# A change to a kernel

A Trainium2 kernel in raw Bass. Each change is traced through the code before it is run; then its result is given, and at the end why.

## The inputs

From the reference program:

~~~python
kernel_name = 'mk_prb_d1_jaxref_r8_1df775'
_drawn_inputs = setup_inputs
def setup_inputs(seed: int=0):
    np.random.seed(seed)
    _w = jnp.asarray
    def _L0_attn_setup():
        import jax, jax.numpy as jnp
        import numpy as np
        B, T, D, H = (4, 256, 128, 16)
        HD = D // H
        EPS = 1e-05
        NEG = 10000000000.0
        key = jax.random.key(seed)
        k1, k2, k3 = jax.random.split(key, 3)
        return {'target': jax.random.normal(k1, (B, T, D), dtype=jnp.float32), 'w_qkv': jax.random.normal(k2, (D, 3 * D), dtype=jnp.float32) * 0.02, 'w_proj': jax.random.normal(k3, (D, D), dtype=jnp.float32) * (0.02 / np.sqrt(24.0)), 'b_proj': jnp.zeros((D,), dtype=jnp.float32), 'ln_gamma': jnp.ones((D,), dtype=jnp.float32), 'ln_beta': jnp.zeros((D,), dtype=jnp.float32)}
    _L0_attn_in = _L0_attn_setup()
    def _L0_ffn_setup():
        import jax, jax.numpy as jnp
        import numpy as np
        E, D, MULT, K = (8, 128, 4, 2)
        B, S = (4, 256)
        H = MULT * D
        key = jax.random.key(seed)
        k0, k1, k2, k3 = jax.random.split(key, 4)
        x = jax.random.normal(k0, (B, S, D), dtype=jnp.float32)
        Wr = jax.random.normal(k1, (E, D), dtype=jnp.float32) * D ** (-0.5)
        W1 = jax.random.normal(k2, (E, D, H), dtype=jnp.float32) * D ** (-0.5)
        b1 = jnp.zeros((E, H), dtype=jnp.float32)
        W2 = jax.random.normal(k3, (E, H, D), dtype=jnp.float32) * H ** (-0.5)
        b2 = jnp.zeros((E, D), dtype=jnp.float32)
        return {'x': x, 'Wr': Wr, 'W1': W1, 'b1': b1, 'W2': W2, 'b2': b2}
    _L0_ffn_in = _L0_ffn_setup()
    _d = {'L0_attn_target': _L0_attn_in['target'], 'L0_attn_w_qkv': _L0_attn_in['w_qkv'], 'L0_attn_w_proj': _L0_attn_in['w_proj'], 'L0_attn_b_proj': _L0_attn_in['b_proj'], 'L0_attn_ln_gamma': _L0_attn_in['ln_gamma'], 'L0_attn_ln_beta': _L0_attn_in['ln_beta'], 'L0_ffn_Wr': _L0_ffn_in['Wr'], 'L0_ffn_W1': _L0_ffn_in['W1'], 'L0_ffn_b1': _L0_ffn_in['b1'], 'L0_ffn_W2': _L0_ffn_in['W2'], 'L0_ffn_b2': _L0_ffn_in['b2']}
    _x0 = _d['L0_attn_target']
    _d['L0_attn_target'] = jax.random.normal(jax.random.fold_in(jax.random.key(seed), 1), (32, 256, 128), dtype=_x0.dtype)
    del _x0
    return _d
def setup_inputs(seed=0):
    import zlib
    import numpy as np
    out = dict(_drawn_inputs(seed))
    spreads = {'L0_attn_b_proj': (0.0, 0.1),
     'L0_attn_ln_gamma': (1.0, 0.2),
     'L0_attn_ln_beta': (0.0, 0.1),
     'L0_ffn_b1': (0.0, 0.544),
     'L0_ffn_b2': (0.0, 0.371)}
    factors = {'L0_attn_w_qkv': 8.0, 'L0_attn_w_proj': 8.0}
    for name, (base, spread) in spreads.items():
        noise = np.random.default_rng([zlib.crc32(name.encode()), seed]).standard_normal(out[name].shape)
        drawn = base * np.exp(spread * noise) if base else spread * noise
        out[name] = jnp.asarray(drawn.astype(out[name].dtype))
    for name, factor in factors.items():
        out[name] = (out[name] * factor).astype(out[name].dtype)
    return out
~~~

## The kernel

This version passes the check below. Parts that the changes do not touch are left out, as marked.

~~~python
from contextlib import ExitStack
import concourse.bass as bass
from concourse import mybir
F32 = mybir.dt.float32
F16 = mybir.dt.float16
BF16 = mybir.dt.bfloat16
I32 = mybir.dt.int32
U32 = mybir.dt.uint32
ALU = mybir.AluOpType
ACT = mybir.ActivationFunctionType
AX = mybir.AxisListType
P = 128
def attention_and_moe(nc, x, w_qkv, w_proj, b_proj, gamma, beta, w_router, w1, b1, w2, b2, out):
    B, T, D = x.shape
    E, _, HID = w1.shape
    H = 16
    HD = D // H
    QT = T // P
    NT = B * QT
    HC = HID // P
    G, J = 4, 4
    ROWS = P // J
    SHIFT_ROW = 3
    LN_EPS = 1e-5
    SCALE = 1.0 / HD ** 0.5
    SHIFT_UNIT = 64.0
    MASKED = 32768.0
    S = 2 * P
    NS = B * T * 2 // S + E
    SW = D + 5
    NOWHERE = float(1 << 29)
    CHUNKS = 4
    TC = NT // CHUNKS
    assert D == P and QT == 2 and HD == 8 and G * J == H and ROWS == 4 * HD
    ctx = ExitStack()
    with ctx:
        def sb(name, shape, dt=F32):
            return ctx.enter_context(nc.sbuf_tensor(name, shape, dt))
        def sem(name):
            return ctx.enter_context(nc.semaphore(name))
        qk_rows = nc.dram_tensor("qk_rows", [2, 2, P, 4, T], F16).ap()
        parts_dram = nc.dram_tensor("parts_dram", [2 * B * T + NS * S, D], F32).ap()
        x_slots = nc.dram_tensor("x_slots", [NS * S, SW], F32).ap()
# ... lines 44 to 84 left out
        mv2 = sb("mv2", [P, QT, 2])
        rstd2 = sb("rstd2", [P, QT])
        y2 = sb("y2", [P, QT, D])
        PIECES = E
# ... lines 89 to 109 left out
        BITS = (E - 1).bit_length()
        UNROLL = 8
        FIELDS = UNROLL + 2
        RUNS = NS // UNROLL + 1
        assert NS % UNROLL == 0 and FIELDS * BITS < 31
        padded_experts = sb("padded_experts", [P, UNROLL * RUNS + 2])
        packed = sb("packed", [P, 2, RUNS])
# ... lines 117 to 133 left out
        Y_BUFS, DEST_BUFS = 4, 8
# ... lines 135 to 138 left out
        LAST_CHUNKS, PART_BUFS = 8, 4
        LC = NT // LAST_CHUNKS
        parts = xn_rows[:, :, :].rearrange("p t d -> p (t d)")[:, 0:NT * D].rearrange("p (b t d) -> p b t d", b=PART_BUFS, d=2 * D)
        wide = [ctx.enter_context(nc.psum_tensor(f"wide{i}", [P, 1024], F32)) for i in range(2)]
        logits = wide[0][:, 0:NT * E].rearrange("p (t e) -> p t e", e=E)
        bank = {n: ctx.enter_context(nc.psum_tensor(f"bank_{n}", [P, 512], F32)) for n in ("maxA", "maxB", "head", "misc")}
# ... lines 145 to 178 left out
        mv2_ready = sem("mv2_ready")
        rstd2_ready = sem("rstd2_ready")
        y2_ready = sem("y2_ready")
        y2_scaled = sem("y2_scaled")
# ... lines 183 to 212 left out
        PROJECT, MAXIMA, SOFT, FINISH, LAST = range(5)
        SEND = FINISH
        STAGES = 5
        USES = [
            ("maxA", "m0", MAXIMA), ("maxB", "m1", MAXIMA),
            ("misc", "qk", PROJECT),
            ("head", "o1", FINISH), ("maxA", "m2", MAXIMA), ("maxB", "m3", MAXIMA),
            ("misc", "v", MAXIMA), ("maxA", "m4", MAXIMA), ("wide0", "s0", SOFT),
            ("maxB", "m5", MAXIMA), ("wide1", "s1", SOFT), ("misc", "oT0", FINISH),
            ("maxA", "m6", MAXIMA), ("maxB", "m7", MAXIMA), ("wide0", "s2", SOFT),
            ("misc", "oT1", FINISH), ("maxA", "m8", MAXIMA), ("maxB", "m9", MAXIMA),
            ("head", "onT", FINISH), ("wide1", "s3", SOFT), ("maxA", "m10", MAXIMA),
            ("wide0", "s4", SOFT), ("maxB", "m11", MAXIMA), ("misc", "proj", FINISH), ("wide1", "s5", SOFT),
            ("head", "o0", SOFT), ("misc", "shift", MAXIMA),
        ]
        LAST_AFTER, SUM_AFTER, SEND_AFTER = "m11", "s0", ("m0", "m0")
        TAIL = 24
        assert (TAIL - STAGES + 1) % 2 == 0
        SCORES = [(0, (0,)), (0, (1,)), (1, (0, 1)), (0, (2,)), (0, (3,)), (1, (2, 3))]
        def has(s, stage):
            return 0 <= s - stage < B if isinstance(s, int) else True
        def use(s, what):
            name = next(n for n, w, _ in USES if w == what)
            mine = [(w, h) for n, w, h in USES if n == name]
            at = [w for w, h in mine if has(s, h)].index(what)
            per_stage = [(h, sum(x == h for _, x in mine)) for h in range(STAGES)]
            if isinstance(s, int):
                return name, at + sum(n * min(max(s - h, 0), B) for h, n in per_stage)
            return name, s * len(mine) + (at - sum(n * h for h, n in per_stage))
        def buf(name):
            return wide[int(name[-1])] if name.startswith("wide") else bank[name]
        def room(eng, s, what):
            name, before = use(s, what)
            if not isinstance(before, int) or before > 0:
                eng.wait_ge(emptied[name], before)
            return buf(name), filled[name]
        def full(eng, s, what):
            name, before = use(s, what)
            eng.wait_ge(filled[name], before + 1)
            return buf(name), emptied[name]
        def made(eng, s, what):
            name, before = use(s, what)
            eng.wait_ge(emptied[name], before + 1)
        def later(eng, sem_, count, when):
            if when:
                eng.wait_ge(sem_, count)
        def beyond(s, n):
            return s > n if isinstance(s, int) else True
        def steps(eng, step, after=((), ()), first_tile=None, written_out=False, in_loop=STAGES - 1):
            experts = None
            first_whole = in_loop if not written_out else TAIL
            count = TAIL - first_whole
            for s in range(1, first_whole):
                step(s, s % 2)
                for other in after[s] if s < len(after) else ():
                    other()
            if count:
                with eng.Fori(0, count // 2) as i:
                    for k in range(2):
                        step(i * 2 + (first_whole + k), k)
            for s in range(first_whole + count, B + STAGES - 1):
                if s == B + 2 and first_tile:
                    experts = first_tile()
                step(s, s % 2)
            return experts
        def experts_of(eng, i):
            return eng.value_load(packed_i[0:1, 0, bass.ds(i, 1)], min_val=0, max_val=(1 << FIELDS * BITS) - 1)
        def expert_of(experts, k, back):
            return (experts >> BITS * (k + 2 - back)) & (E - 1)
        def tiles(eng, step, load=True, experts=None, begun=0):
            for s in range(begun, UNROLL):
                step(s, s, experts)
            with eng.Fori(0, NS // UNROLL - 1) as i:
                experts = experts_of(eng, i + 1) if load else None
                for k in range(UNROLL):
                    step(i * UNROLL + (UNROLL + k), k, experts)
            experts = experts_of(eng, NS // UNROLL) if load else None
            step(NS, 0, experts)
            step(NS + 1, 1, experts)
        def first(s):
            return s < NS if isinstance(s, int) else True
        def hides(s):
            return 1 <= s <= NS if isinstance(s, int) else True
        def pieces(s):
            if not isinstance(s, int):
                return ()
            return [i for i in range(PIECES) if s == TAIL + i + (i == PIECES - 1)]
        def sends(s, what):
            if s < TAIL:
                places = SEND_AFTER
                begin = 2 * (s - SEND)
            else:
                places = ("m0", "m0", "m0") if (s - TAIL) % 2 == 0 else SEND_AFTER
                begin = 2 * (TAIL - SEND) + (5 * (s - TAIL) + 1) // 2
            return [t for u, t in enumerate(range(begin, begin + len(places))) if places[u] == what and 0 <= t < NT]
        def part_of(i, low):
            w, at = 2 * (2 * i // PIECES) + low, 2 * HID * (i % (PIECES // 2))
            return w_parts[:, w, at:at + 2 * HID]
        def second(s):
            return s >= 2 if isinstance(s, int) else True
        GROUPS = NT // 4
        ACT_GROUPS = 13
        ROUTER_SCALE = 64.0
        BETA_PARTS = 8
        ROUTE_PICKED = 11
        EXPERTS_PACKED = 16
        ROUTE_DONE = 27
        ROUTE_WEIGHTS = 31
        MOMENTS = [(0, 8), (8, 16), (16, 24), (24, 40), (40, 56), (56, 64)]
        assert NT == 64
        EARLY_AFTER = 4
        TRANSPOSED = ("maxA", "maxB", "head")
        def transposed(g):
            return bank[TRANSPOSED[g % 3]]
        def part_of_group(g, w):
            return xnT16[:, 2 * g:2 * g + 2, w, :]
        def wait_normed(eng, g):
            if g < ACT_GROUPS:
                eng.wait_ge(normed_act, g + 1)
            else:
                eng.wait_ge(normed_dve, g - ACT_GROUPS + 1)
        block = ctx.enter_context(nc.Block())
        @block.sync
        def _(sp):
# ... lines 337 to 340 left out
            def load_piece(i):
                w = w1[2 * i:2 * i + 2].rearrange("e p h -> p e h") if i < PIECES // 2 else \
                    w2[2 * i - PIECES:2 * i + 2 - PIECES].rearrange("e (c p) d -> p (e c) d", p=P)
                sp.dma_start(piece[i % 2].rearrange("p (a b) -> p a b", b=w.shape[2]), w).then_inc(piece_loaded[i % 2], 16)
            def fill_slots(begin, end):
                xs = x_slots.rearrange("(c p r) d -> c p (r d)", c=16, p=P)
                for c in range(begin, end):
                    sp.dma_start(xs[c, :, :], fill[:, :, :].rearrange("p r d -> p (r d)")).then_inc(slots_filled, 16)
            def load_experts():
                with nc.allow_non_contiguous_dma(reason="biases by hidden unit, once"):
                    sp.dma_start(b1_all[:, :, :], b1.rearrange("e (c p) -> p e c", p=P)).then_inc(expert_weights, 16)
                sp.dma_start(b2_twice[:, :, :], b2.rearrange("(o e) d -> o e d", o=1).to_broadcast([2, E, D])).then_inc(expert_weights, 16)
                for i in range(2):
                    load_piece(i)
            def load_half(b, par, h):
                gs = slice(2 * h, 2 * h + 2)
                qr = qk_rows[par, 0, :, :, :].rearrange("(g j d) t q -> j (d t) g q", g=G, j=J)
                kr = qk_rows[par, 1, :, :, :].rearrange("(g jd) t q -> (jd t) g q", g=G)
                for j in range(J):
                    rows = slice(ROWS * j, ROWS * (j + 1))
                    sp.dma_start(q_diag[rows, par, gs, j, :], qr[j, :, gs, :]).then_inc(half_loaded[h], 16)
                sp.dma_start(k_cat[:, par, gs, :], kr[:, gs, :]).then_inc(half_loaded[h], 16)
            def step(s, par):
                for i in pieces(s):
                    if 1 <= i < PIECES - 1:
                        sp.wait_ge(piece_low, i)
                        load_piece(i + 1)
                if has(s, PROJECT):
                    made(sp, s, "qk")
                    sp.nop(nofuse=True)
                    sp.wait_ge(qk_high_ready, s + 1)
                    sp.nop(nofuse=True)
                    sp.dma_start(qk_rows[par, :, :, :, :].rearrange("c p t q -> p c (t q)"),
                                 split[:, :, :].rearrange("p (c t) q -> p c (t q)", c=2)).then_inc(rows_stored, 16)
                    if has(s, SOFT):
                        name, before = use(s, "s2")
                        sp.wait_ge(filled[name], before + 1)
                    sp.wait_ge(rows_stored, s * 16 + 16)
                    sp.nop(nofuse=True)
                    load_half(s, par, 0)
                    if has(s, SOFT):
                        name, before = use(s, "s5")
                        sp.wait_ge(filled[name], before + 1)
                        sp.nop(nofuse=True)
                    load_half(s, par, 1)
                if has(s, MAXIMA):
                    b = s - MAXIMA
                    made(sp, s, "shift")
                    sp.nop(nofuse=True)
                    for j in range(J):
                        row = ROWS * j + SHIFT_ROW
# ... lines 392 to 403 left out
            def tile(s, k, experts):
                quad = k % 4
                if not first(s):
                    return
                later(sp, xg_used, s * 2 - 6, beyond(s, 3))
                sp.nop(nofuse=True)
                sp.dma_start(xg[:, quad, :, :], x_slots[bass.ds(s * S, S), :].rearrange("(t p) d -> p t d", p=P)).then_inc(xg_loaded[quad], 16)
            tiles(sp, tile, load=False)
# ... lines 412 to 416 left out
                    sp.wait_ge(out_ready, c - PART_BUFS + 1)
                sp.dma_start(parts[:, c % PART_BUFS, :, :], both[:, LC * c:LC * (c + 1), :]).then_inc(parts_loaded[c % PART_BUFS], 16)
        @block.gpsimd
        def _(pool):
            pool.memset(head_edge[:, :], 0.0).then_inc(consts, 1)
            pool.memset(eps[:, :], LN_EPS).then_inc(consts, 1)
            pool.memset(padded_experts[:, :], 0.0).then_inc(consts, 1)
            pool.memset(split[:, :, :], 0.0).then_inc(consts, 1)
            pool.memset(ident[:, :], 0.0).then_inc(consts, 1)
            pool.memset(ident16[:, :], 0.0).then_inc(consts, 1)
            pool.memset(mask16[:, :], 0.0).then_inc(consts, 1)
            pool.memset(half[:, :], -0.5).then_inc(consts, 1)
            pool.memset(ones[:, :], 1.0).then_inc(consts, 1)
            pool.memset(ones16[:, :], 1.0).then_inc(consts, 1)
            pool.memset(one_rows[:, :], 1.0).then_inc(consts, 1)
            pool.memset(after16[:, :], 0.0).then_inc(consts, 1)
            pool.wait_ge(consts, 12)
            pool.affine_select(out=head_edge[:, :], in_=head_edge[:, :], compare_op=ALU.not_equal, fill=1.0, base=0,
                               pattern=[[-HD, H]], channel_multiplier=1).then_inc(consts, 1)
            pool.affine_select(out=ident[:, :], in_=ident[:, :], compare_op=ALU.not_equal, fill=1.0, base=0,
                               pattern=[[-1, P]], channel_multiplier=1).then_inc(consts, 1)
            pool.affine_select(out=ident16[:, :], in_=ident16[:, :], compare_op=ALU.not_equal, fill=MASKED, base=0,
                               pattern=[[-1, P]], channel_multiplier=1).then_inc(consts, 1)
            pool.affine_select(out=mask16[:, :], in_=mask16[:, :], compare_op=ALU.is_ge, fill=-MASKED, base=0,
                               pattern=[[-1, P]], channel_multiplier=1).then_inc(consts, 1)
            pool.affine_select(out=after16[:, :], in_=after16[:, :], compare_op=ALU.is_gt, fill=-1.0, base=0,
                               pattern=[[1, P]], channel_multiplier=-1).then_inc(consts, 1)
            pool.iota(order[:, :], pattern=[[-1, E]], base=E, channel_multiplier=0,
                      allow_small_or_imprecise_dtypes=True).then_inc(consts, 1)
            pool.iota(tile_start[:, :], pattern=[[S, NS]], base=0, channel_multiplier=0,
                      allow_small_or_imprecise_dtypes=True).then_inc(consts, 1)
            pool.iota(xn_rows[:, :, D + 1], pattern=[[2 * P, NT]], base=0, channel_multiplier=2,
                      allow_small_or_imprecise_dtypes=True).then_inc(consts, 1)
            pool.memset(xn_rows[:, :, D + 3], 1.0).then_inc(consts, 1)
            pool.iota(minus_row[:, :], pattern=[[0, 1]], base=0, channel_multiplier=-1,
                      allow_small_or_imprecise_dtypes=True).then_inc(consts, 1)
            pool.iota(spare_row[:, :], pattern=[[P, NS * 2]], base=2 * B * T, channel_multiplier=1,
                      allow_small_or_imprecise_dtypes=True).then_inc(consts, 1)
            pool.memset(fill[:, :, :], 0.0).then_inc(consts, 1)
            pool.wait_ge(consts, 24)
            pool.memset(fill[:, :, D + 1], NOWHERE).then_inc(fill_ready, 1)
            for c, (begin, end) in enumerate(MOMENTS):
                if c < 2:
                    pool.memset(q_diag[:, 0, 2 * c:2 * c + 2, :, :], 0.0).then_inc(consts, 1)
                pool.wait_ge(var_ready, c + 1)
                pool.tensor_tensor(rstd[:, begin:end], var[:, begin:end], half[:, 0:end - begin], ALU.pow).then_inc(rstd_ready, 1)
                if c == 1:
                    pool.wait_ge(w_high, 1)
                    pool.tensor_tensor(w16[:, 1, :], wqkv[:, :], w16[:, 0, :], ALU.subtract).then_inc(w_low, 1)
                elif c == 2:
                    pool.memset(q_diag[:, 1, :, :, :], 0.0).then_inc(consts, 1)
                elif c == 3:
                    pool.memset(v_aug[:, :, :, :, :], 0.0).then_inc(consts, 1)
                    pool.wait_ge(consts, 28)
                    pool.memset(v_aug[:, :, :, :, HD:HD + 1], 1.0).then_inc(consts, 1)
            pool.memset(goes_on[:, :, :], 1.0).then_inc(consts, 1)
            pool.wait_ge(consts, 30)
            pool.memset(goes_on[:, :, 0], 0.0).then_inc(consts, 1)
            def add_beta(begin, count):
                mine = x_all[:, begin:begin + count, :]
                pool.tensor_tensor(mine, mine, beta_bc[:, :].rearrange("p (o d) -> p o d", o=1).to_broadcast([P, count, D]),
                                   ALU.add).then_inc(res_ready if begin + count == NT // 2 else offset_ready, 1)
            wait_normed(pool, ACT_GROUPS - 1)
            wait_normed(pool, GROUPS - 1)
            pool.wait_ge(weights_loaded, 64)
            pool.wait_ge(route, ROUTE_PICKED + 1)
            for c in range(BETA_PARTS // 2):
                add_beta(NT // BETA_PARTS * c, NT // BETA_PARTS)
            def send_tile(t):
                for c in range(2):
                    pool.indirect_dma_start(out=x_slots, out_offset=bass.IndirectOffsetOnAxis(ap=slot_i[:, t, c:c + 1], axis=0),
                                            in_=xn_rows[:, t, :], in_offset=None).then_inc(sent[t % 2], 16)
            def mask(s, u):
                made(pool, s, f"s{u}")
                pool.nop(nofuse=True)
                n, width = (J, T) if SCORES[u][0] == 0 else (2 * J, P)
                part = probs[:, u, :].rearrange("p (j q) -> p j q", q=width)[:, :, 0:P]
                pool.affine_select(out=part, in_=part, compare_op=ALU.is_ge, fill=0.0, base=0,
                                   pattern=[[0, n], [1, P]], channel_multiplier=-1).then_inc(probs_ready, 1)
            def add_normed(b):
                pool.wait_ge(y2_scaled, b * QT + QT)
                mine = x_all[:, b * QT:(b + 1) * QT, :]
                pool.tensor_tensor(mine, mine, y2[:, :, :], ALU.add).then_inc(res_ready, 1)
            def powers(s):
                b = s - LAST
                pool.wait_ge(mv2_ready, b * 3 + 3)
                pool.tensor_tensor(rstd2[:, :], mv2[:, :, 1], half[:, 0:QT], ALU.pow).then_inc(rstd2_ready, 1)
            def sums(s):
                b = s - FINISH
                if has(s - 1, FINISH):
                    made(pool, s - 1, "proj")
                pool.tensor_tensor(xpb[:, :, :], xn_all[:, bass.ds(b * QT, QT), :],
                                   bproj_bc[:, :].rearrange("p (o d) -> p o d", o=1).to_broadcast([P, QT, D]), ALU.add).then_inc(xpb_ready, 1)
            def step(s, par):
                if isinstance(s, int) and s == SEND:
                    pool.wait_ge(slots_filled, 256)
                    pool.wait_ge(route, ROUTE_WEIGHTS)
                for _, what, stage_ in USES:
                    if what[0] == "s" and what != "shift" and has(s, SOFT):
                        mask(s, int(what[1:]))
                    for t in sends(s, what):
                        send_tile(t)
                    if what == "m0" and 5 <= s < 5 + B // 2:
                        add_beta(QT * (B // 2 + s - 5), QT)
                    if what == SUM_AFTER and has(s - 1, LAST):
                        add_normed(s - 1 - LAST)
                    if what == SUM_AFTER and has(s, LAST):
                        powers(s)
                    if what == SUM_AFTER and has(s, FINISH):
                        sums(s)
                if s == B + LAST - 1:
                    add_normed(s - LAST)
            steps(pool, step, written_out=True)
            def tile(s, k, experts):
                if second(s):
                    of = (k - 2) % DEST_BUFS
                    pool.wait_ge(y_ready, s * 2 - 2)
                    pool.nop(nofuse=True)
                    for t in range(2):
                        pool.indirect_dma_start(out=parts_dram, out_offset=bass.IndirectOffsetOnAxis(ap=dest[:, of, t:t + 1].bitcast(U32), axis=0),
                                                in_=y[:, of % Y_BUFS, t, :], in_offset=None).then_inc(placed[of], 16)
            tiles(pool, tile, load=False)
        @block.scalar
        def _(act):
            act.dma_start(wr[:, :], w_router).then_inc(router_loaded, 16)
            act.dma_start(wqkv[:, :], w_qkv).then_inc(qkv_loaded, 16)
            act.dma_start(wp[:, :], w_proj).then_inc(weights_loaded, 16)
            act.dma_start(bproj_bc[:, :], b_proj.rearrange("(o d) -> o d", o=1).to_broadcast([P, D])).then_inc(weights_loaded, 16)
            act.dma_start(gamma_bc[:, :], gamma.rearrange("(o d) -> o d", o=1).to_broadcast([P, D])).then_inc(weights_loaded, 16)
            act.dma_start(beta_bc[:, :], beta.rearrange("(o d) -> o d", o=1).to_broadcast([P, D])).then_inc(weights_loaded, 16)
            act.wait_ge(qkv_loaded, 16)
            act.activation(w16[:, 0, :], wqkv[:, :], ACT.Copy).then_inc(w_high, 1)
            act.wait_ge(wrT_filled, 1)
            act.activation(wr16[:, 0, :], bank["head"][:, 0:E], ACT.Copy, scale=ROUTER_SCALE).then_inc(wr_high, 1)
            def high_group(g):
                act.wait_ge(xnT_filled, g + 1)
                act.activation(part_of_group(g, 0), transposed(g)[:, :].rearrange("p (b q) -> p b q", b=2), ACT.Copy).then_inc(x_high, 1)
            def exp_of_logits():
                act.wait_ge(less_top, 2)
                act.activation(prob[:, :, :], prob[:, :, :], ACT.Exp, scale=1.0 / ROUTER_SCALE).then_inc(exp_router, 1)
                act.activation(top[:, 1, :], top[:, 1, :], ACT.Exp, scale=1.0 / ROUTER_SCALE).then_inc(exp_router, 1)
            def copy(s, what, dst, cols, rows=P, scale=1.0):
                ps, empty = full(act, s, what)
                act.activation(dst, ps[0:rows, 0:cols], ACT.Copy, scale=scale).then_inc(empty, 1)
            def exp(s, u):
                ps, empty = full(act, s, f"s{u}")
                act.activation(probs[:, u, :], ps[:, :], ACT.Exp, scale=SCALE).then_inc(empty, 1)
            def high_piece(i):
                act.wait_ge(piece_loaded[i % 2], 16 * (i // 2 + 1))
                act.activation(part_of(i, 0), piece[i % 2], ACT.Copy).then_inc(piece_high, 1)
            def step(s, par):
                for _, what, stage_ in USES:
                    if not has(s, stage_):
                        pass
                    elif what == "qk":
                        ps, _ = full(act, s, what)
                        later(act, rows_stored, s * 16, beyond(s, 0))
                        act.activation(split[:, 0:5:4, :], ps[:, :].rearrange("p (c q) -> p c q", c=2), ACT.Copy).then_inc(qk_hi_ready, 1)
                    elif what == "v":
                        ps, empty = full(act, s, what)
                        act.activation(v_aug[:, 1 - par, :, :, 0:HD],
                                       ps[:, 0:QT * D].rearrange("p (t h d) -> p t h d", t=QT, h=H), ACT.Copy).then_inc(empty, 1)
                        for i in pieces(s):
                            high_piece(i)
                    elif what in ("o0", "o1"):
                        ps, empty = full(act, s, what)
                        half_ = int(what[1:])
                        act.activation(o_T[:, 2 * half_:2 * half_ + 2, :], ps[:, :], ACT.Copy).then_inc(empty, 1)
                    elif what == "onT":
                        copy(s, what, o_nT[:, :], T)
                    elif what == "shift":
                        copy(s, what, shift_T[:, :], T, rows=H, scale=1.0 / SHIFT_UNIT)
                    elif what[0] == "s":
                        exp(s, int(what[1:]))
                if has(s, LAST):
                    b = s - LAST
                    act.wait_ge(rstd2_ready, b * 1 + 1)
                    act.wait_ge(y2_ready, b * QT + (QT + 1))
                    for t in range(QT):
                        act.activation(y2[:, t, :], y2[:, t, :], ACT.Copy, scale=rstd2[:, t:t + 1]).then_inc(y2_scaled, 1)
            def hidden(s, par, e, half_):
                act.wait_ge(h_filled, s * 2 + (half_ + 1))
                for c in range(HC // 2 * half_, HC // 2 * (half_ + 1)):
                    act.activation(hT[:, par, c, :], wide[par][:, S * c:S * (c + 1)], ACT.Gelu,
                                   bias=b1_all[:, bass.ds(e, 1), c:c + 1].rearrange("p a b -> p (a b)")).then_inc(h_ready, 1)
            def high_hidden(s, par, half_):
                cs = slice(HC // 2 * half_, HC // 2 * (half_ + 1))
                act.wait_ge(h_ready, s * HC + HC // 2 * (half_ + 1))
                act.activation(hT_parts[:, par, 0, cs, :], hT[:, par, cs, :], ACT.Copy).then_inc(h_high, 1)
            def tile(s, k, experts):
                quad = k % 4
                par = quad % 2
                if hides(s):
                    hidden(s - 1, 1 - par, expert_of(experts, k, 1), 0)
                if first(s):
                    act.wait_ge(xg_T_filled, s + 1)
                    act.activation(xgT[:, par, 0, :], bank[("maxA", "misc")[par]][:, 0:S], ACT.Copy).then_inc(xg_T_high, 1)
                if hides(s):
                    high_hidden(s - 1, 1 - par, 0)
                    hidden(s - 1, 1 - par, expert_of(experts, k, 1), 1)
                if second(s):
                    of = (k - 2) % DEST_BUFS
                    before = (k - 2 - Y_BUFS) % DEST_BUFS
                    later(act, placed[before], (s - k) * 4 + (32 if k >= 2 + Y_BUFS else 0), beyond(s, 1 + Y_BUFS))
                    act.wait_ge(xg_used, s * 2 - 2)
                    act.wait_ge(y_filled, s - 1)
                    for t in range(2):
                        act.activation(y[:, of % Y_BUFS, t, :], bank[("head", "maxB")[par]][:, D * t:D * (t + 1)], ACT.Copy,
                                       scale=chosen[:, of, t, 0:1]).then_inc(y_ready, 1)
            def first_tile():
                act.wait_ge(expert_weights, 32)
                act.wait_ge(packing, EXPERTS_PACKED)
                experts = experts_of(act, 0)
                tile(0, 0, experts)
                return experts
# ... lines 632 to 651 left out
        def _(dve):
            V = nc.vector
# ... lines 654 to 658 left out
            def normalise_group(g):
                for t in range(4 * g, 4 * g + 4):
                    ins = V.tensor_scalar(xn_all[:, t, :], x_all[:, t, :], mean[:, t:t + 1], rstd[:, t:t + 1], ALU.subtract, ALU.mult)
                ins.then_inc(normed_dve, 1)
            def low_group(g):
                dve.wait_ge(x_high, g + 1)
                V.tensor_tensor(part_of_group(g, 1), transposed(g)[:, :].rearrange("p (b q) -> p b q", b=2), part_of_group(g, 0),
                                ALU.subtract).then_inc(x_low, 1)
            def low_router():
                dve.wait_ge(wr_high, 1)
                V.scalar_tensor_tensor(out=wr16[:, 1, :], in0=bank["head"][:, 0:E], scalar=ROUTER_SCALE, in1=wr16[:, 0, :],
                                       op0=ALU.mult, op1=ALU.subtract).then_inc(wr_low, 1)
            def tiles_moments(begin, end):
                for t in range(begin, end):
                    if t % 8 == 0:
                        dve.wait_ge(x_loaded[t // 8], 16)
                    V.bn_stats(stats[:, t, :], x_all[:, t, :]).then_inc(prep, 1)
# ... lines 676 to 695 left out
            def offsets(c):
                cols = slice(*MOMENTS[c])
                dve.wait_ge(rstd_ready, c + 1)
                V.scalar_tensor_tensor(out=offset[:, cols], in0=mean[:, cols], scalar=-0.5, in1=rstd[:, cols],
                                       op0=ALU.mult, op1=ALU.mult).then_inc(moments_ready, 1)
            route_count = 0
            def then(ins):
                nonlocal route_count
                route_count += 1
                ins.then_inc(route, 1)
                dve.wait_ge(route, route_count)
            def over_experts(a):
                return a.rearrange("p (t o) -> p t o", o=1).to_broadcast([P, NT, E])
            def over_tiles(a, n_):
                return a.rearrange("p (o e) -> p o e", o=1).to_broadcast([P, n_, E])
# ... lines 711 to 727 left out
                nonlocal route_count
                V.tensor_tensor(prob[:, :, :], logits[:, :, :], over_experts(top[:, 0, :]), ALU.subtract).then_inc(less_top, 1)
                V.tensor_tensor(top[:, 1, :], top[:, 1, :], top[:, 0, :], ALU.subtract).then_inc(less_top, 1)
                dve.wait_ge(route_counts, 1)
                total = wide[1][:, 512:1024]
                then(V.tensor_reduce(padded[:, :], total.rearrange("p (e t) -> p e t", e=E), axis=AX.X, op=ALU.add))
                then(V.tensor_scalar(padded_i[:, :], padded[:, :], float(S - 1), None, ALU.add))
                then(V.tensor_scalar(padded_i[:, :], padded_i[:, :], S.bit_length() - 1, None, ALU.logical_shift_right))
                then(V.tensor_scalar(padded[:, :], padded_i[:, :], float(S), None, ALU.mult))
                then(V.tensor_tensor_scan(ends[:, :], ones[:, 0:E], padded[:, :], 0.0, ALU.mult, ALU.add))
                then(V.tensor_tensor(padded[:, :], ends[:, :], padded[:, :], ALU.subtract))
                first_tile_total = total.rearrange("p (e t) -> p e t", e=E)[:, :, 0]
                then(V.tensor_tensor(first_tile_total, first_tile_total, padded[:, :], ALU.add))
                dve.wait_ge(consts, 31)
                then(V.tensor_tensor_scan(place_by_expert[:, :, :].rearrange("p e t -> p (e t)"), goes_on[:, :, :].rearrange("p e t -> p (e t)"), total, 0.0,
                                          ALU.mult, ALU.add))
                then(V.tensor_tensor(rank[:, :, :], wide[1][:, 0:512].rearrange("p (t e) -> p t e", e=E),
                                     place_by_expert[:, :, :].rearrange("p e t -> p t e"), ALU.add))
                for c in range(2):
                    V.tensor_tensor((others, place)[c][:, :, :], pick16[:, c, :, :], rank[:, :, :], ALU.mult).then_inc(route, 1)
                    route_count += 1
                for c in range(2):
                    dve.wait_ge(route, route_count - 1)
                    V.tensor_reduce(slot[:, c, :], (others, place)[c][:, :, :], axis=AX.X, op=ALU.add).then_inc(route, 1)
                    route_count += 1
                for c in range(2):
                    dve.wait_ge(route, route_count - 1)
                    then(V.tensor_copy(slot_i[:, :, c], slot[:, c, :]))
                assert route_count == ROUTE_DONE, route_count
            def weights():
                nonlocal route_count
                dve.wait_ge(exp_router, 2)
                then(V.tensor_reduce(red[:, :], prob[:, :, :], axis=AX.X, op=ALU.add))
                V.tensor_scalar(xn_rows[:, :, D + 4], best[:, 0, :], -1.0, float(E), ALU.mult, ALU.add).then_inc(route, 1)
                route_count += 1
                then(V.reciprocal(xn_rows[:, :, D], red[:, :]))
                then(V.scalar_tensor_tensor(out=xn_rows[:, :, D + 2], in0=top[:, 1, :], scalar=-1.0, in1=xn_rows[:, :, D],
                                            op0=ALU.add, op1=ALU.mult))
                assert route_count == ROUTE_WEIGHTS, route_count
            packing_count = 0
            def then_pack(ins):
                nonlocal packing_count
                packing_count += 1
                ins.then_inc(packing, 1)
                dve.wait_ge(packing, packing_count)
            def pack_experts(part):
                if part == 0:
                    dve.wait_ge(slots_filled, 256)
                    then_pack(V.tensor_tensor(past[:, :, :], tile_start[:, :].rearrange("p (t o) -> p t o", o=1).to_broadcast([P, NS, E]),
                                              over_tiles(ends[:, :], NS), ALU.is_ge))
                    then_pack(V.tensor_reduce(expert[:, :], past[:, :, :], axis=AX.X, op=ALU.add))
                    then_pack(V.tensor_scalar(padded_experts[:, 2:2 + NS], expert[:, :], float(E - 1), None, ALU.min))
                for j in (range(0, 0), range(0, 4), range(4, 8), range(8, FIELDS))[part]:
                    u, place = divmod(j, FIELDS // 2)
                    field = padded_experts[:, j:j + UNROLL * (RUNS - 1) + 1:UNROLL]
                    if place == 0:
                        then_pack(V.tensor_copy(packed[:, u, :], field))
                    else:
                        then_pack(V.scalar_tensor_tensor(out=packed[:, u, :], in0=field, scalar=float(1 << BITS * place), in1=packed[:, u, :],
                                                    op0=ALU.mult, op1=ALU.add))
                if part == 3:
                    then_pack(V.tensor_copy(packed_i[:, :, :], packed[:, :, :]))
                    then_pack(V.tensor_scalar(packed_i[:, 1, :], packed_i[:, 1, :], BITS * FIELDS // 2, None, ALU.logical_shift_left))
                    then_pack(V.tensor_tensor(packed_i[:, 0, :], packed_i[:, 0, :], packed_i[:, 1, :], ALU.bitwise_or))
                    assert packing_count == EXPERTS_PACKED, packing_count
            FAR = 1e38
            def maximum(s, m):
                ps, empty = full(dve, s, f"m{m}")
                g, u = divmod(m, 3)
                if u == 0:
                    dst, nh = shift[:, 0, :, g], 4
                else:
                    dst, nh = shift[:, 1, 2 * (u - 1):2 * u, g], 2
                V.tensor_reduce(dst, ps[:, :].rearrange("p (j k) -> p j k", j=nh), axis=AX.X, op=ALU.max,
                                negate=True).then_inc(empty, 1)
            def normalise(s, t):
                ps, empty = full(dve, s, f"oT{t}")
                heads = ps[:, :].rearrange("p (h r) -> p h r", r=ROWS)
                V.reciprocal(rden[:, :], heads[:, :, HD]).then_inc(rden_ready, 1)
                dve.wait_ge(rden_ready, (s - FINISH) * 2 + (t + 1))
                V.tensor_tensor(o_n[:, t, :, :], heads[:, :, 0:HD],
                                rden[:, :].rearrange("p (h o) -> p h o", o=1).to_broadcast([P, H, HD]), ALU.mult).then_inc(empty, 1)
            def low_parts(s):
                ps, empty = full(dve, s, "qk")
                dve.wait_ge(qk_hi_ready, s + 1)
                V.tensor_tensor(split[:, 2:6:3, :], ps[:, :].rearrange("p (c q) -> p c q", c=2),
                                split[:, 0:5:4, :], ALU.subtract).then_inc(empty, 1)
                V.tensor_copy(split[:, 1:7:5, :], split[:, 0:5:4, :]).then_inc(qk_high_ready, 1)
            def add_and_measure(s):
                b = s - FINISH
                ps, empty = full(dve, s, "proj")
                dve.wait_ge(xpb_ready, b * 1 + 1)
                if has(s, LAST):
                    dve.wait_ge(y2_ready, (s - LAST) * QT + (QT + 1))
                V.tensor_tensor(x2[:, :, :], ps[:, 0:QT * D].rearrange("p (t d) -> p t d", t=QT), xpb[:, :, :], ALU.add).then_inc(empty, 1)
                made(dve, s, "proj")
                for t in range(QT):
                    V.bn_stats(st2[:, t, :], x2[:, t, :]).then_inc(st2_ready, 1)
                dve.wait_ge(st2_ready, b * 2 + 2)
                dve.nop(nofuse=True)
                for t in range(QT):
                    V.bn_aggr(mv2[:, t, :], st2[:, t, :]).then_inc(mv2_ready, 1)
                dve.wait_ge(mv2_ready, b * 3 + 2)
                V.tensor_scalar(mv2[:, :, 1], mv2[:, :, 1], LN_EPS, None, ALU.add).then_inc(mv2_ready, 1)
            def last(s):
                b = s - LAST
                dve.wait_ge(res_ready, b * 1 + 1)
                for t in range(QT):
                    V.scalar_tensor_tensor(out=y2[:, t, :], in0=x2[:, t, :], scalar=mv2[:, t, 0:1], in1=gamma_bc[:, :],
                                           op0=ALU.subtract, op1=ALU.mult).then_inc(y2_ready, 1)
            def step(s, par):
                for _, what, stage_ in USES:
                    if not has(s, stage_):
                        pass
                    elif what[0] == "m":
                        maximum(s, int(what[1:]))
                    elif what == "qk":
                        low_parts(s)
                    elif what[:2] == "oT":
                        normalise(s, int(what[2:]))
                        if what == "oT1" and isinstance(s, int) and s == B + 1:
                            split_b2()
                    elif what == "proj":
                        add_and_measure(s)
                        for i in pieces(s) if isinstance(s, int) else ():
                            low_piece(i)
                    if what == LAST_AFTER and has(s, LAST):
                        last(s)
                if isinstance(s, int) and s == SOFT:
                    weights()
                if isinstance(s, int) and FINISH < s <= FINISH + 4:
                    pack_experts(s - FINISH - 1)
            def low_piece(i):
                dve.wait_ge(piece_high, i + 1)
                V.tensor_tensor(part_of(i, 1), piece[i % 2], part_of(i, 0), ALU.subtract).then_inc(piece_low, 1)
            def split_b2():
                dve.wait_ge(rows_stored, 16 * B)
                dve.wait_ge(expert_weights, 32)
                V.memset(b2_parts[:, :, :], 0.0).then_inc(b2_ready, 1)
                V.tensor_copy(b2_high[0:2, :, :], b2_twice[:, :, :]).then_inc(b2_ready, 1)
                dve.wait_ge(b2_ready, 2)
                V.scalar_tensor_tensor(out=b2_parts[0:2, :, :], in0=b2_high[0:2, :, :], scalar=minus_row[:, :], in1=b2_twice[:, :, :],
                                       op0=ALU.mult, op1=ALU.add).then_inc(b2_ready, 1)
            def low_hidden(s, par, half_):
                cs = slice(HC // 2 * half_, HC // 2 * (half_ + 1))
                if half_ == 0:
                    dve.wait_ge(h_high, s + 1)
                else:
                    dve.wait_ge(h_ready, s * HC + HC)
                    V.tensor_copy(hT_parts[:, par, 0, cs, :], hT[:, par, cs, :]).then_inc(h_high_2, 1)
                    dve.wait_ge(h_high_2, s + 1)
                V.tensor_tensor(hT_parts[:, par, 1, cs, :], hT[:, par, cs, :], hT_parts[:, par, 0, cs, :],
                                ALU.subtract).then_inc(h_parts_ready, 1)
            def tile(s, k, experts):
                quad = k % 4
                par = quad % 2
                if first(s):
                    dve.wait_ge(xg_loaded[quad], (s - quad) * 4 + 16)
                    V.scalar_tensor_tensor(out=chosen[:, k, :, :], in0=xg[:, quad, :, D + 4:D + 5].to_broadcast([P, 2, 2]),
                                           scalar=padded_experts[:, bass.ds(s + 2, 1)], in1=xg[:, quad, :, D + 2:D + 4],
                                           op0=ALU.not_equal, op1=ALU.mult).then_inc(choosing, 1)
                    dve.wait_ge(choosing, s + 1)
                    V.tensor_tensor(chosen[:, k, :, :], chosen[:, k, :, :], xg[:, quad, :, D:D + 2], ALU.add).then_inc(xg_used, 1)
                    dve.wait_ge(xg_T_high, s + 1)
                    V.tensor_tensor(xgT[:, par, 1, :], bank[("maxA", "misc")[par]][:, 0:S], xgT[:, par, 0, :], ALU.subtract).then_inc(xg_T_ready, 1)
                    later(dve, placed[k], (s - k) * 4, beyond(s, DEST_BUFS - 1))
                    dve.wait_ge(xg_used, s * 2 + 1)
                    V.tensor_tensor(dest[:, k, :], chosen[:, k, :, 1], spare_row[:, bass.ds(s * 2, 2)], ALU.min).then_inc(xg_used, 1)
                if hides(s):
                    low_hidden(s - 1, 1 - par, 0)
                    low_hidden(s - 1, 1 - par, 1)
            def half_of_mean(c):
                nonlocal prep_count
                V.tensor_scalar(mean[:, 4 * c:], mean[:, 4 * c:], 0.5, None, ALU.mult).then_inc(prep, 1)
                prep_count += 1
                dve.wait_ge(prep, prep_count)
            tiles_moments(0, 8)
            moments(0)
            tiles_moments(8, 12)
            offsets(0)
            tiles_moments(12, 16)
            moments(1)
            tiles_moments(16, 20)
            offsets(1)
            low_router()
            tiles_moments(20, 24)
            moments(2)
            tiles_moments(24, 28)
            low_group(0)
            offsets(2)
            tiles_moments(28, 32)
            low_group(1)
            tiles_moments(32, 40)
            moments(3)
            low_group(2)
            tiles_moments(40, 48)
            offsets(3)
            low_group(3)
            tiles_moments(48, 56)
            moments(4)
            low_group(4)
# ... lines 929 to 942 left out
            picks()
            steps(dve, step, in_loop=FINISH + 5, after=((), (places,)), first_tile=lambda: tile(0, 0, None))
            tiles(dve, tile, load=False, begun=1)
            dve.wait_ge(res_ready, B + 1)
# ... lines 947 to 955 left out
        def _(pe):
            M = nc.tensor.matmul
# ... lines 958 to 960 left out
            PRODUCTS = ((0, 0), (0, 1), (1, 0))
            def router(g):
                pe.wait_ge(x_low, g + 1)
                for t in range(4 * g, 4 * g + 4):
                    for n_, (xp, wp_) in enumerate(PRODUCTS):
                        last = M(logits[:, t, :], xnT16[:, t // 2, xp, P * (t % 2):P * (t % 2 + 1)], wr16[:, wp_, :],
                                 start=(n_ == 0), stop=(n_ == 2), skip_group_check=True)
                if g == GROUPS - 1:
                    last.then_inc(logits_filled, 1)
            def count_picks():
                pe.wait_ge(route, ROUTE_PICKED + 1)
                for n_, (counting, order_) in enumerate(((after16, "p t e -> p (t e)"), (ones16, "p t e -> p e t"))):
                    for c in range(2):
                        last = M(wide[1][:, 512 * n_:512 * (n_ + 1)], counting[:, :], pick16[:, c, :, :].rearrange(order_),
                                 start=(c == 0), stop=(c == 1))
                last.then_inc(route_counts, 1)
            def step(s, par):
# ... lines 978 to 1018 left out
                def project_qk():
                    ps, fill_ = room(pe, s, "qk")
                    for c in range(2):
                        for n_, (wp_, xp) in enumerate(PRODUCTS):
                            last = M(ps[:, T * c:T * (c + 1)], w16[:, wp_, D * c:D * (c + 1)],
                                     xnT16[:, bass.ds(s, 1), xp, :].rearrange("p a q -> p (a q)"), start=(n_ == 0), stop=(n_ == 2))
                    last.then_inc(fill_, 1)
                def project_v():
                    ps, fill_ = room(pe, s, "v")
                    for t in range(QT):
                        for n_, (xp, wp_) in enumerate(PRODUCTS):
                            last = M(ps[:, D * t:D * (t + 1)], xnT16[:, bass.ds(s - 1, 1), xp, P * t:P * (t + 1)].rearrange("p a q -> p (a q)"),
                                     w16[:, wp_, 2 * D:3 * D], start=(n_ == 0), stop=(n_ == 2))
                    last.then_inc(fill_, 1)
                def transpose_sums(t):
                    ps, fill_ = room(pe, s, f"oT{t}")
                    if t == 0:
                        made(pe, s, "o1")
                    for g in range(G):
                        last = nc.tensor.transpose(ps[:, P * g:P * (g + 1)], o_T[:, g, P * t:P * (t + 1)], ident[:, :])
                    last.then_inc(fill_, 1)
                def transpose_shifts():
                    made(pe, s, "m10")
                    made(pe, s, "m11")
                    ps, fill_ = room(pe, s, "shift")
                    for t in range(QT):
                        last = nc.tensor.transpose(ps[0:H, P * t:P * (t + 1)],
                                                   shift[:, t, :, :].rearrange("p j g -> p (j g)"), ident[:, :])
                    last.then_inc(fill_, 1)
                def transpose_normed():
                    made(pe, s, "oT1")
                    ps, fill_ = room(pe, s, "onT")
                    for t in range(QT):
                        last = nc.tensor.transpose(ps[:, P * t:P * (t + 1)], o_n[:, t, :, :].rearrange("p h d -> p (h d)"), ident[:, :])
                    last.then_inc(fill_, 1)
                def project_out():
                    made(pe, s, "onT")
                    ps, fill_ = room(pe, s, "proj")
                    for t in range(QT):
                        last = M(ps[:, D * t:D * (t + 1)], o_nT[:, P * t:P * (t + 1)], wp[:, :], start=True, stop=True)
                    last.then_inc(fill_, 1)
                for _, what, stage_ in USES:
                    if not has(s, stage_):
                        continue
                    if what == "o1":
                        values(1, 1 - par, (s - FINISH) * 6 + 6)
                    elif what == "o0":
                        made(pe, s - 1, "v")
                        values(0, par, b * 6 + 3)
                    elif what[0] == "m":
                        if what in ("m0", "m6"):
                            pe.wait_ge(half_loaded[what == "m6"], (s - MAXIMA) * 80 + 80)
                        maxima(int(what[1:]))
                    elif what[0] == "s" and what != "shift":
                        if what == "s0":
                            if isinstance(s, int) and s == SOFT:
                                pe.wait_ge(route, ROUTE_DONE)
                            pe.wait_ge(shift_loaded, b * (16 * J) + 16 * J)
# ... lines 1077 to 1082 left out
            def all_emptied(names):
                for name in names:
                    pe.wait_ge(emptied[name], B * sum(n == name for n, _, _ in USES))
            def tile(s, k, experts):
# ... lines 1087 to 1095 left out
                if second(s):
# ... lines 1097 to 1101 left out
                    for c in range(HC):
                        if c % 2 == 0:
                            pe.wait_ge(h_parts_ready, s * 2 + (c // 2 - 3))
                        for t in range(2):
                            for n_, (hp, wp_) in enumerate(PRODUCTS):
                                last = M(results[:, D * t:D * (t + 1)], hT_parts[:, par, hp, c, P * t:P * (t + 1)],
                                         w2_parts[:, wp_, bass.ds(e_2, 1), c, :].rearrange("p a d -> p (a d)"),
                                         start=False, stop=(c == HC - 1 and n_ == 2), skip_group_check=True)
                    last.then_inc(y_filled, 1)
                if first(s):
# ... lines 1112 to 1118 left out
            def first_tile():
                all_emptied(("maxA", "wide0"))
                pe.wait_ge(piece_low, PIECES)
                pe.wait_ge(b2_ready, 3)
                pe.wait_ge(packing, EXPERTS_PACKED)
                experts = experts_of(pe, 0)
                tile(0, 0, experts)
                return experts
# ... lines 1127 to 1147 left out
_INS = {
# ... lines 1149 to 1152 left out
def kernel(**inputs):
# ... lines 1154 to 1158 left out
    for name, short in _INS.items():
        a = np.ascontiguousarray(inputs[name])
        arrays[f"in_{short}"] = a
        args[short] = nc.dram_tensor(f"in_{short}", a.shape, mybir.dt.from_np(a.dtype), kind="ExternalInput").ap()
    out = nc.dram_tensor("out_0", inputs["L0_attn_target"].shape, F32, kind="ExternalOutput").ap()
# ... lines 1164 to 1167 left out
~~~

## The check

Each version is built for the chip and then run in the instruction-level simulator with its race detector on. The run must end, and the outputs must be finite and agree with the reference within bounds. A version can fail by a data race, a semaphore race, a deadlock, NaN or inf, wrong values, a read of memory that it has not written, or a refusal by the build. The simulator fills memory that was never written with NaN and refuses most reads of bytes that still belong to an earlier tile.

## Change 1, to the kernel above

~~~diff
--- before.py
+++ after.py
@@ -514,6 +514,8 @@
                 for _, what, stage_ in USES:
                     if what[0] == "s" and what != "shift" and has(s, SOFT):
                         mask(s, int(what[1:]))
+                    if what == "m0" and has(s, FINISH):
+                        sums(s)
                     for t in sends(s, what):
                         send_tile(t)
                     if what == "m0" and 5 <= s < 5 + B // 2:
@@ -522,8 +524,6 @@
                         add_normed(s - 1 - LAST)
                     if what == SUM_AFTER and has(s, LAST):
                         powers(s)
-                    if what == SUM_AFTER and has(s, FINISH):
-                        sums(s)
                 if s == B + LAST - 1:
                     add_normed(s - LAST)
             steps(pool, step, written_out=True)
~~~

### Trace

1. The diff, hunk by hunk.
- Hunk 1 adds `if what == "m0" and has(s, FINISH): sums(s)` in the GpSimd `step`, before the `send_tile` loop. It touches `xpb` (written), `xn_all` and `bproj_bc` (read), `xpb_ready` (incremented) and `emptied["misc"]` (waited through `made(pool, s - 1, "proj")`).
- Hunk 2 removes the same call at `SUM_AFTER` ("s0"), where it followed `mask(s, 0)`, `add_normed` and `powers`.

2. Shapes. `assert NT == 64` with QT = 2 gives B = 32. FINISH = 3, LAST = 4. With `written_out=True`, `first_whole` = 24 and `count` = 0, so s runs as an integer from 1 to 35. `sums` runs for s = 3..34 with b = 0..31, once a step as before. `xpb_ready` reaches b+1, matching `dve.wait_ge(xpb_ready, b * 1 + 1)`. Engine and operands are unchanged and lie in SBUF.

3. New order at "m0" in step s: `sums(s)`, the sends, then `add_beta` for 5 <= s < 21. At "s0": `mask(s, 0)`, `add_normed(s - 5)`, `powers(s)`. No wait is deleted; the "proj" wait comes earlier, and `sums` loses the cover of the waits in `mask(s, 0)`, `add_normed` and `powers`.

4. Can `xpb` be overwritten while VectorE still reads it? The reader is `V.tensor_tensor(x2, ps, xpb, ALU.add).then_inc(empty, 1)` in `add_and_measure(s - 1)`. The misc uses are qk, v, oT0, oT1, proj, shift. For s = 4, `use(3, "proj")` gives at = 4, plus qk 3, MAXIMA 2×2 = 4, FINISH 0, so 11, and the wait is `emptied >= 12`. Counting: step 0 has 1 use, steps 1 and 2 have 3 each, total 7; proj is the fifth of step 3, the twelfth. The wait is that reader's completion. For s = 34: step 33 has oT0, oT1, proj, at = 2, plus 32 + 64 + 3×30 = 188, wait 189. The hazard is closed by `made(pool, s - 1, "proj")`. At s = 3 `has(2, FINISH)` is false and no earlier reader exists.

5. Is the previous write of `xpb` ordered? `sums(s - 1)` increments `xpb_ready`, VectorE waits for it, reads, increments `emptied`, and `sums(s)` waits for that. The chain is whole.

6. Are the inputs written before s = 3? `wait_normed(pool, 12)` and `wait_normed(pool, 15)` wait for `normed_act >= 13` and `normed_dve >= 3`, all 16 groups of `xn_all`. `pool.wait_ge(weights_loaded, 64)` counts all four DMAs, `bproj_bc` among them. Both precede `steps`.

7. Can the earlier wait deadlock? Proj of step s−1 on VectorE needs `xpb_ready` from `sums(s - 1)`, issued in GpSimd step s−1. It needs TensorE's chain from "o1" of step s−1, whose values rest on masks of step s−2. It needs `y2_ready` from `last`, which waits for `res_ready` from `add_normed` at "s0" of GpSimd step s−1. Everything lies in earlier GpSimd steps. Between "m0" and "s0" the sends and `add_beta` now sit behind the wait, and at "s0" so do `mask(s, 0)`, `add_normed(s - 5)` and `powers(s)`. Slot readers start in `first_tile` at s = 34 or later, and sends end at step 32 (begin = 42 + (5×8+1)//2 = 62, tiles 62 and 63). `add_beta` increments `res_ready` only when begin + count = 32, in the preamble; in the steps begin is 32 or more. The readers of `offset_ready` are not among the printed waits. No cycle appears.

8. Can `xpb_ready` overshoot a wait? Increment b+1 comes after `emptied` of proj s−1, which follows VectorE's wait for value b. Each increment is thus ordered after the previous wait, and the wait for b+1 can be met by one increment only.

9. Neighbours on GpSimd. The Trainium skill, "GPSIMD Engine Reference", states that consecutive Pool instructions are no barrier between the Q7 cores. Before `sums(s)` stands `mask(s - 1, 5)` on `probs`; after it `send_tile` reads `xn_rows` and `slot_i`, and `add_beta` updates `x_all`. None names `xpb`. The allocation of `xpb` and `xn_all` (lines 44 to 84) is left out, so aliasing is not shown. If `xn_all` views `xn_rows`, both accesses are reads.

10. Did the old place order anything downstream? `mask(s, 1)` onward followed the proj wait and still does. `xpb_ready` formerly followed `add_normed(s - 5)` and `powers(s)`. `add_and_measure(s)` rewrites `mv2`, which `powers(s)` reads. Is that still ordered? On VectorE "m11" precedes "proj", so `last(s)` runs first and waits for `res_ready >= b + 1`, b = s−4. That count is the preamble's one plus `add_normed(0..s-5)`. `add_normed(s - 5)` is issued before `powers(s)`, so it does not cover it.

11. Following it. For s = 4: `powers(4)` reads `mv2[:, :, 1]` and increments `rstd2_ready`, waited only by ScalarE at the end of its step 4. `add_and_measure(4)` writes `mv2` with `bn_aggr` after waiting for filled proj, `xpb_ready >= 2`, `y2_ready`, `emptied`, `st2_ready`. `xpb_ready` = 2 is now raised before `powers(4)`. Proj on TensorE follows "o1" (probs count 12, masks of step 3), "onT" and maxima; "o0", which needs masks issued after `powers(4)`, comes after proj. ScalarE's scaling follows its `onT` copy. No printed line orders `bn_aggr` after `powers(4)`.

12. Weighing. `xpb` is safe, no deadlock shows, and counts hold. The write of `mv2` in step 4 is unordered against the GpSimd read in `powers(4)`, and this repeats each step. TensorE's `scores` and `values` waits are left out. The forecast is a data race on `mv2`.

Verdict before the run: it fails with a data race (chance of passing: 10 in 100).

### Result

The version failed with a data race.

~~~text
RaceCondition: Single-core race (core 0)
WRITE(mv2) without proper synchronization with prior op READ(mv2) which is Pool instruction #72, but this WRITE is only synchronized with Pool instructions through #66.
Prior Instruction I-811 :  PL TensorTensor wait:S[mv2_ready]>=3 out=[dt.float32@rstd2_set:[[2, 128], [1, 2]]] in=[dt.float32@mv2_set+1:[[4, 128], [2, 2]], dt.float32@half_set:[[16, 128], [1, 2]]] op=AluOpType.pow  update:S[rstd2_ready]++1
Current Instruction I-3976 : DVE BNStatsAggregate out=[dt.float32@mv2_set:[[4, 128], [1, 2]]] in=[dt.float32@st2_set:[[12, 128], [1, 6]]]  update:S[mv2_ready]++1
~~~

## Trying a fix

Steps 10 to 12 found this fault: I-811, the `pow` in `powers(4)` that waits for `mv2_ready>=3`, reads `mv2`, and I-3976 is `bn_aggr` in `add_and_measure`, ordered with Pool through #66 only, not #72. VectorE needs a wait on `rstd2_ready` before `bn_aggr`.

~~~diff
--- before.py
+++ after.py
@@ -824,4 +824,6 @@
                 for t in range(QT):
                     V.bn_stats(st2[:, t, :], x2[:, t, :]).then_inc(st2_ready, 1)
+                if has(s, LAST):
+                    dve.wait_ge(rstd2_ready, (s - LAST) * 1 + 1)
                 dve.wait_ge(st2_ready, b * 2 + 2)
                 dve.nop(nofuse=True)
~~~

`powers(s)` raises `rstd2_ready` to s - 3, the count now awaited before `mv2` is rewritten; at s = 3 there is no such reader. `powers(s)` needs `mv2_ready` from the previous VectorE step and a mask whose scores precede "proj", so no cycle appears. The next increment needs a later `mv2_ready`, hence follows this wait. The early `sums(s)` stays. Left-out waits and a further hidden race are the remaining risk, and a small one. Chance of passing: 90 in 100.

The patched version passed the check.

The pass confirms that the wait on `rstd2_ready` orders the `mv2` pair and that the early `sums(s)` brings no other fault in the simulator; the patched version was not run on a chip. It cures the fault and keeps the whole change. It forbids the overlap of `bn_aggr` in step s with `powers(s)`, which is the race itself and which the kernel before the change did not allow either. A second buffer for `mv2` would be another place to mend.

## Why change 1 failed

The rule comes from the Trainium skill, "Trainium Architecture — The Big Picture": engines run in parallel and are ordered only by semaphores. Before the change, `sums(s)` followed `powers(s)` on GpSimd, so VectorE's wait on `xpb_ready` also covered the read of `mv2`. On a chip, `rstd2` could be computed from the next batch's variance before `LN_EPS` is added.

The trace in hindsight. Steps 10 and 11 decided it, and they hold: they asked what the old position of `sums` had ordered downstream.

Step 9 rested on the left-out allocations of `xpb` and `xn_all`, step 7 on unprinted readers of `offset_ready`, steps 11 and 12 on the left-out waits in `scores` and `values`. The message settles the last: no hidden wait covered the read in `powers(4)`. The patched version, which keeps `sums` at "m0", settles the deadlock and aliasing doubts for the simulator run.

To carry over. When an instruction that increments a semaphore moves earlier in its engine's stream, list the instructions it passes and check whether anything behind a wait on that semaphore overwrites what those instructions read, or reads or overwrites what they write, with no other wait to order the two.
